# A change to a kernel

A Trainium2 kernel in raw Bass. Each change is traced through the code before it is run; then its result is given, and at the end why.

## The inputs

From the reference program:

~~~python
kernel_name = 'mk_sandwich_d1_jaxref_r8_345f2d'
~~~

The reference program's inputs, by name, type and shape:

~~~text
L0_attn_x: float32 [4, 256, 256]
L0_attn_norm_w: float32 [256]
L0_attn_in_proj_w: float32 [1024, 256]
L0_attn_conv_w: float32 [512, 1, 4]
L0_attn_conv_b: float32 [512]
L0_attn_x_proj_w: float32 [33, 512]
L0_attn_dt_w: float32 [512, 1]
L0_attn_dt_b: float32 [512]
L0_attn_A_log: float32 [512, 16]
L0_attn_D_param: float32 [512]
L0_attn_out_proj_w: float32 [256, 512]
L0_ffn_router_weight: float32 [32, 256]
L0_ffn_e_bias: float32 [32]
L0_ffn_Wg: float32 [32, 176, 256]
L0_ffn_Wu: float32 [32, 176, 256]
L0_ffn_Wd: float32 [32, 256, 176]
L0_ffn_sWg: float32 [352, 256]
L0_ffn_sWu: float32 [352, 256]
L0_ffn_sWd: float32 [256, 352]
~~~

## The kernel

This version passes the check below. Parts that the changes do not touch are left out, as marked.

~~~python
import math
from contextlib import ExitStack
import concourse.bass as bass
import numpy as np
from concourse import mybir
ALU = mybir.AluOpType
ACT = mybir.ActivationFunctionType
AX = mybir.AxisListType
F32 = mybir.dt.float32
F32R = mybir.dt.float32r
BF16 = mybir.dt.bfloat16
F16 = mybir.dt.float16
I32 = mybir.dt.int32
P = 128
BATCH, SEQ, D = 4, 256, 256
TOK = BATCH * SEQ
NT = TOK // P
HALF = 512
NH = TOK // HALF
TPH = NT // NH
KD = D // P
DI = 512
NQ = DI // P
NS = 16
KC = 4
NX = 2 * NS + 1
EPS = 1e-5
E, I, SI = 32, 176, 352
# ... lines 29 to 35 left out
LEAD = NH * NBS
HI = I // 2
GU = 2 * I
WE = KD * GU + 2 * D
HR = P // 2
HALVES = (TOK * TOPK + E * (HR - 1)) // HR
TILES = (HALVES + 1) // 2
SLOTS = TILES
AHEAD = 4
assert TILES % AHEAD == 0
ROW = D + 2 * E
EARLY_E, SECOND_E, THIRD_E = 13, 20, 28
GROUP_E = 4
XG, YB, WBUF = 4, 4, 4
BIG = 1.5 * 2 ** 23
BOUNDED = "DVE takes the minimum with the last expert, and a sum of zeros and ones is not negative"
TILE_WORK = XG * ROW + 2 * KD * P + 4 * I + 4 * P + YB * D + 4 * SLOTS + YB
NOWHERE = 2.0 ** 20
LOW = TOPK // 2
YROWS = TOK * TOPK
# ... lines 56 to 67 stand in the diff
OFF_CONV = OFF_NW + KD
OFF_CB = OFF_CONV + NQ * KC
OFF_XP = OFF_CB + NQ
OFF_DTW = OFF_XP + NQ * NX
OFF_DTB = OFF_DTW + NQ
OFF_AL = OFF_DTB + NQ
OFF_DP = OFF_AL + NQ * NS
OFF_RW = OFF_DP + NQ
OFF_TOK = OFF_RW + KD * E
OFF_LANE64 = OFF_TOK + NT
OFF_IOTA = OFF_LANE64 + 1
OFF_EPS = OFF_IOTA + 2
NPAR = OFF_EPS + 1
UNITS = NS * NQ
def turned(u):
    return u % 2 == 0 and u < UNITS - 2
def turned_upto(u):
    return sum(turned(v) for v in range(u + 1))
def direct_upto(u):
    return u + 1 - turned_upto(u)
# ... lines 88 to 98 left out
def build(nc, x, w_in, params, w_out, e_bias, w_shared, w_exp, ident_d, sel_row_d, sel_c_d, sums_d, iotas_d, out):
    with ExitStack() as ctx:
        def sb(name, shape, dt=F32):
            return ctx.enter_context(nc.sbuf_tensor(name, shape, dt))
        def sem(name):
            return ctx.enter_context(nc.semaphore(name))
        x_sb = sb("x_sb", [P, NT, D])
        x1 = sb("x1", [P, NT, D])
        par = sb("par", [P, NPAR])
# ... lines 108 to 119 left out
        with ExitStack() as early:
# ... lines 121 to 123 left out
            cacc = sbe("cacc", [P, 2, TOK])
            win = sbe("win", [P, KD, 2 * DI])
            gap = 2 * NS // 4 * TOK - (NT * D + 2 * TOK + KD * 2 * DI)
            sbe("gap", [P, gap])
            xnh = sbe("xnh", [P, KD, TOK], F32R)
            xnl = sbe("xnl", [P, KD, TOK], F32R)
            winh = sbe("winh", [P, KD, 2 * DI], F32R)
            winl = sbe("winl", [P, KD, 2 * DI], F32R)
        with ExitStack() as scanning:
            def sbs(name, shape, dt=F32):
                return scanning.enter_context(nc.sbuf_tensor(name, shape, dt))
            bbc = sbs("bbc", [P, NS, TOK])
            xs = sbs("xs", [NX, TOK])
            xdt = sbs("xdt", [P, TOK])
            c3 = sbs("c3", [3 * 2 * NS, TOK], BF16)
            sp_abs = sbs("sp_abs", [P, TOK])
            sp_exp = sbs("sp_exp", [P, TOK])
            sp_w = sbs("sp_w", [P, TOK])
            sp_relu = sbs("sp_relu", [P, TOK])
            dt = sbs("dt", [P, 2, TOK])
            dtu = sbs("dtu", [P, 2, TOK])
            dbu = sbs("dbu", [P, 4, TOK])
            with ExitStack() as splitting:
                cmid = splitting.enter_context(nc.sbuf_tensor("cmid", [2 * NS, TOK], BF16))
                cres = splitting.enter_context(nc.sbuf_tensor("cres", [2 * NS, 2, TOK], F32))
            hs = sbs("hs", [P, 4, TOK])
            token_c = sbs("token_c", [P, NT, NS])
# ... lines 151 to 153 left out
            xc = sbs("xc", [P, NQ, TOK])
            sz = sbs("sz", [P, NQ, TOK])
            hct = sbs("hct", [P, 2, TOK])
        with ExitStack() as routing:
# ... lines 158 to 161 left out
            scoresT = sbr("scoresT", [E, TOK])
            xn2 = sbr("xn2", [P, NT, D])
            xfh = sbr("xfh", [P, KD, TOK], F32R)
            xfl = sbr("xfl", [P, KD, TOK], F32R)
# ... lines 166 to 169 left out
            sg = sbr("sg", [P, 2, HALF])
            hbuf = sbr("hbuf", [P, 2, HALF])
            hh = sbr("hh", [P, 2, HALF], F32R)
            hl = sbr("hl", [P, 2, HALF], F32R)
            sumsT = sbr("sumsT", [P, KD, TOK])
            used = EARLY_E * WE + 3 * RING * WB + TOK + NT * D + 2 * KD * TOK + 2 * KD * E + 8 * HALF + KD * TOK
# ... lines 176 to 189 left out
        selrow = token_c[0:NX, :, :].rearrange("p t n -> p (t n)")
# ... lines 191 to 209 left out
        ps = ctx.enter_context(nc.psum_tensor("ps", [P, 8, HALF], F32))
        def pair(k):
            return ps[:, 2 * k:2 * k + 2, :].rearrange("p a b -> p (a b)")
        rows_d = nc.dram_tensor("token_rows", [TOK, ROW], F32, kind="Internal").ap()
        y_d = nc.dram_tensor("expert_rows", [YROWS, D], F32, kind="Internal").ap()
        b_scratch = nc.dram_tensor("b_scratch", [NX, TOK], F32, kind="Internal").ap()
        s_x = [sem(f"x_loaded{g}") for g in range(NH)]
        s_par = sem("params_loaded")
        s_id = sem("ident_loaded")
        s_win = [sem(f"w_in_loaded{g}") for g in range(2)]
        s_wout = sem("w_out_loaded")
        s_sel = sem("selectors_loaded")
        s_bw = sem("b_rows_stored")
        s_bbc = [sem(f"b_broadcast{k}") for k in range(len(B_PIECES))]
        s_out = sem("out_stored")
        dve_step = sem("dve_step")
        s_var = sem("variance_ready")
        s_sd = sem("deviation_ready")
        s_x1 = sem("x1_ready")
        s_xn = sem("xn_ready")
        s_tp = sem("transposed")
        s_xnh = sem("xn_high_ready")
# ... lines 232 to 241 stand in the diff
        s_dtb = sem("dt_row_broadcast")
        s_xdt = sem("xdt_ready")
        s_c3 = sem("c_parts_ready")
        s_a = sem("a_ready")
        s_ea = sem("exp_a_log_ready")
# ... lines 247 to 253 stand in the diff
        s_da = sem("decay_ready")
        s_dbu0 = sem("first_dbu_ready")
        s_dbu = sem("dbu_ready")
        s_scan = sem("scan_done")
        s_cb = sem("c_broadcast_done")
        s_hc = sem("hc_ready")
        s_ctp = sem("c_transposed")
        s_tr = sem("h_turned")
        s_ev = sem("h_turned_times_c")
        s_y = sem("y_added")
        s_yz = sem("yz_ready")
        s_o = sem("out_proj_done")
        s_r = sem("last_residual_sum_ready")
        s_sd2 = sem("deviation2_ready")
        s_sd3 = sem("deviation3_ready")
        s_var2 = sem("variance2_ready")
        s_var3 = sem("variance3_ready")
        s_xf = sem("xf_ready")
        s_tp2 = sem("xf_transposed")
# ... lines 273 to 336 left out
        def _(sp):
            xt = x.rearrange("b s d -> (b s) d").rearrange("(t p) d -> p t d", p=P)
            def load_x(g):
                sp.dma_start(x_sb[:, g * TPH:(g + 1) * TPH, :], xt[:, g * TPH:(g + 1) * TPH, :]).then_inc(s_x[g], 16)
            def load_w_in(g):
                sp.dma_start(win[:, :, g * DI:(g + 1) * DI], w_in[:, :, g * DI:(g + 1) * DI]).then_inc(s_win[g], 16)
            load_x(0)
            sp.dma_start(idn[:], ident_d).then_inc(s_id, 16)
            sp.dma_start(par[:], params).then_inc(s_par, 16)
            load_x(1)
            load_w_in(0)
            load_w_in(1)
            sp.dma_start(selrow, sel_row_d).then_inc(s_sel, 16)
            sp.dma_start(selc[:], sel_c_d).then_inc(s_sel, 16)
            sp.dma_start(wout[:], w_out).then_inc(s_wout, 16)
            sp.dma_start(eb[:], e_bias.rearrange("(a e) -> a e", a=1).to_broadcast([P, E])).then_inc(s_wout, 16)
            for h in range(NH):
                sp.wait_ge(s_xs[h], 1)
            sp.dma_start(b_scratch, xs[:]).then_inc(s_bw, 16)
            sp.wait_ge(s_bw, 16)
# ... lines 357 to 363 stand in the diff
                    sp.dma_start(xdt[:], b_scratch[NX - 1:NX, :].to_broadcast([P, TOK])).then_inc(s_xdt, 16)
            sp.dma_start(csum[:], sums_d).then_inc(s_con, 16)
            sp.wait_ge(s_dbu, NS * NQ - 1)
            sp.wait_ge(s_scan, NS * NQ - 1)
            for b in range(RING):
                sp.dma_start(wraw[:, b, :], w_shared[b]).then_inc(s_wld[b], 16)
            def load_expert(e):
                sp.dma_start(wexp[:, e * WE:(e + 1) * WE], w_exp[e]).then_inc(s_wx[e // GROUP_E], 16)
            for e in range(EARLY_E):
                load_expert(e)
            sp.wait_ge(s_yz, NQ + 1)
            sp.wait_ge(s_o, NT)
            sp.dma_start(iotas[:], iotas_d).then_inc(s_con, 16)
            sp.wait_ge(s_wl, NBS)
            load_expert(EARLY_E)
            sp.wait_ge(s_u, LEAD)
            sp.wait_ge(s_rows, 32)
            for e in range(EARLY_E + 1, SECOND_E):
                load_expert(e)
            sp.wait_ge(s_d, LEAD)
            sp.wait_ge(s_tx, 3)
            for e in range(SECOND_E, THIRD_E):
                load_expert(e)
            sp.wait_ge(s_tp3, NT)
            for e in range(THIRD_E, E):
                load_expert(e)
            for k in range(YB):
                sp.wait_ge(s_sca[k], 16 * ((TILES - k + YB - 1) // YB))
            sp.wait_ge(s_dn, TILES)
            yt = y_d.rearrange("(p t k) d -> p t k d", p=P, t=NT)
            for t in range(NT):
                sp.dma_start(yall[:, t, 0:LOW, :], yt[:, t, 0:LOW, :]).then_inc(s_fl[t], 16)
            ot = out.rearrange("b s d -> (b s) d").rearrange("(t p) d -> p t d", p=P)
            for t in range(NT - 1):
                sp.wait_ge(s_fin, t + 1)
                sp.dma_start(ot[:, t, :], x1[:, t, :]).then_inc(s_out, 16)
            sp.wait_ge(s_lf, 1)
            sp.dma_start(ot[:, NT - 1, :], more[:, NT - 1, :]).then_inc(s_out, 16)
            sp.wait_ge(s_out, 16 * NT)
        @block.tensor
        def _(pe):
            def keep_warm(n, bank, moving, cols):
                for _ in range(n):
                    mm = nc.tensor.matmul(ps[:, bank, 0:cols], idn[:], moving, start=True, stop=True)
                return mm
            pe.wait_ge(s_id, 16)
            keep_warm(WARM_START, 7, idn[:], P)
            for g in range(NH):
                if g:
                    keep_warm(WARM_BETWEEN, 7, idn[:], P)
                for t in range(g * TPH, (g + 1) * TPH):
                    pe.wait_ge(s_xn, t + 1)
                    for k in range(KD):
                        mm = nc.tensor.transpose(ps[:, 2 * g + k, (t % TPH) * P:(t % TPH + 1) * P],
                                                 xn[:, t, k * P:(k + 1) * P], idn[:])
                mm.then_inc(s_tp, 1)
            keep_warm(WARM_IN_PROJ, 7, idn[:], P)
            def in_proj(j):
                slot = IN_SLOT[j]
                rows = slice(j * P, (j + 1) * P)
                for h in range(NH):
                    cols = slice(h * HALF, (h + 1) * HALF)
                    for n, (w, r) in enumerate(((winh, xnh), (winh, xnl), (winl, xnh))):
                        for k in range(KD):
                            if j == 0 and n == 0:
                                pe.wait_ge(s_xnh, KD * h + k + 1)
                            if j == 0 and n == 1:
                                pe.wait_ge(s_xnl, KD * h + k + 1)
                            if j == 0 and n == 2:
# ... lines 433 to 470 stand in the diff
                for t in range(NT):
                    mm = nc.tensor.transpose(ps[:, 7, t * NX:(t + 1) * NX], xs[:, t * P:(t + 1) * P], idn[0:NX, 0:NX])
                mm.then_inc(s_ctp, 1)
            def c_bcast(u):
                for h in range(NH):
                    if turned(u - 1):
                        pe.wait_ge(s_ev, 2 * turned_upto(u - 1) - 1 + h)
                    else:
                        pe.wait_ge(s_hc, direct_upto(u - 1))
                    mm = nc.tensor.matmul(ps[:, 4 + h, :], selc[:, u % NS, :], c3[:, h * HALF:(h + 1) * HALF], start=True,
                                          stop=True)
                mm.then_inc(s_cb, 1)
            def y_skip(q, piece):
                cols = slice(piece * QUARTER, (piece + 1) * QUARTER)
                nc.tensor.matmul(pair(3)[:, cols], ddiag[:, q, :], xc[:, q, cols], start=False, stop=False,
                                 skip_group_check=True)
            def y_add(u):
                pe.wait_ge(s_hc, direct_upto(u))
                for h in range(NH):
                    mm = nc.tensor.matmul(ps[:, 6 + h, :], idn[:], hs[:, u % 4, h * HALF:(h + 1) * HALF],
                                          start=False, stop=(u % NS == NS - 1), skip_group_check=True)
                mm.then_inc(s_y, 1)
            def turn_h(u):
                pe.wait_ge(s_scan, u + 1)
                if u:
                    pe.wait_ge(s_hc, direct_upto(u - 1))
                for t in range(NT):
                    mm = nc.tensor.transpose(ps[:, 4 + t // TPH, t % TPH * P:(t % TPH + 1) * P],
                                             hs[:, u % 4, t * P:(t + 1) * P], idn[:])
                    if t % TPH == TPH - 1:
                        mm.then_inc(s_tr, 1)
            def y_add_turned(u):
                if u % NS == 0 and u:
                    pe.wait_ge(s_yz, u // NS)
                for t in range(NT):
                    if t % TPH == 0:
                        pe.wait_ge(s_ev, 2 * turned_upto(u) - 1 + t // TPH)
                    mm = nc.tensor.matmul(ps[:, 6 + t // TPH, t % TPH * P:(t % TPH + 1) * P],
# ... lines 509 to 519 stand in the diff
            pe.wait_ge(s_dd, 1)
            for u in range(1, UNITS - 3, 2):
                if u % NS == NS - 1:
                    y_add(u)
                    turn_h(u + 1)
                else:
                    turn_h(u + 1)
                    y_add(u)
                if u % NS in (3, 5, 7, 9):
                    y_skip(u // NS, (u % NS - 3) // 2)
                c_bcast(u + 2)
                y_add_turned(u + 1)
            c_bcast(UNITS - 2)
            y_add(UNITS - 3)
            c_bcast(UNITS - 1)
            y_add(UNITS - 2)
            def out_proj(t, blocks):
                for q in blocks:
                    mm = nc.tensor.matmul(ps[:, t, 0:D], sz[:, q, t * P:(t + 1) * P], wout[:, q, :],
                                          start=(q == 0), stop=(q == NQ - 1))
                return mm
            def y_add_half(h):
                pe.wait_ge(s_hc, direct_upto(UNITS - 1) + h)
                nc.tensor.matmul(ps[:, 6 + h, :], idn[:], hs[:, 3, h * HALF:(h + 1) * HALF], start=False, stop=True,
# ... lines 544 to 565 left out
            def from_parts(dst, high, low, cols, x_wait=None):
                parts = [(w, xfh, k) for k in range(KD) for w in (high, low)] + [(high, xfl, k) for k in range(KD)]
                for n, (w, r, k) in enumerate(parts):
# ... lines 569 to 572 left out
                    mm = nc.tensor.matmul(dst, w[k], r[:, k, cols], start=(n == 0), stop=(n == len(parts) - 1),
                                          skip_group_check=True)
                return mm
            def logits(h):
                pe.wait_ge(s_xl, KD * (h + 1))
                pe.wait_ge(s_rwl, 1)
                from_parts(ps[0:E, LOGIT_BANK[h], :], [rwh[:, k, :] for k in range(KD)], [rwl[:, k, :] for k in range(KD)],
                           slice(h * HALF, (h + 1) * HALF)).then_inc(s_lg, 1)
            def transpose_scores():
                pe.wait_ge(s_sc, NH)
# ... lines 583 to 598 left out
            def slot_tokens():
                first = (NT + 1) * E
                for t in range(NT):
# ... lines 602 to 605 left out
                    for k in range(TOPK):
                        mm = nc.tensor.matmul(ps[:, ROUTER_BANK, first:first + SLOTS], lo[:, k, :], hi[:, k, :],
# ... lines 608 to 610 left out
                    keep_warm(WARM_STEP, GATE_BANK[0], idn[:], P)
# ... lines 612 to 617 left out
            def three(dst, w_cols, rhs_h, rhs_l, slot, start, stop):
                for n, (w, r) in enumerate(((wh, rhs_h), (wh, rhs_l), (wl, rhs_h))):
                    mm = nc.tensor.matmul(dst, w[:, slot, w_cols], r, start=(start and n == 0), stop=(stop and n == 2),
                                          skip_group_check=True)
                return mm
            def gate_up(half, par2, slot, b, step, up_bank, up_wait, first=False, x_wait=None, between=None):
                cols = slice(half * HALF, (half + 1) * HALF)
                pe.wait_ge(s_wl, b + 1)
                if not first:
                    pe.wait_ge(s_sg, step - 1)
                def weights(w, which):
                    return [w[:, slot, (which * KD + k) * P:(which * KD + k + 1) * P] for k in range(KD)]
                from_parts(ps[:, GATE_BANK[par2], :], weights(wh, 0), weights(wl, 0), cols, x_wait).then_inc(s_g, 1)
# ... lines 631 to 634 left out
                from_parts(ps[:, up_bank, :], weights(wh, 1), weights(wl, 1), cols).then_inc(s_u, 1)
            def down(half, par2, slot, steps, first, last):
                pe.wait_ge(s_hl, steps)
                for dblk in range(KD):
                    mm = three(ps[:, 2 * dblk + half, :], slice(2 * KD * P + dblk * P, 2 * KD * P + (dblk + 1) * P),
                               hh[:, par2, :], hl[:, par2, :], slot, first, last)
# ... lines 641 to 644 left out
            keep_warm(WARM_BETWEEN, 1, idn[:], P)
# ... lines 646 to 672 left out
            keep_warm(WARM_INDEX, GATE_BANK[0], idn[:], P)
# ... lines 674 to 676 left out
            keep_warm(WARM_TILES, GATE_BANK[0], idn[:], P)
# ... lines 678 to 685 left out
            def tile_gate_up(j, at):
# ... lines 687 to 692 left out
                for k in range(KD):
                    for h in range(2):
                        mm = nc.tensor.matmul(ps[h * HR:(h + 1) * HR, GUB[j % 2], 0:GU],
                                              xt[:, j % 2, k * P + h * HR:k * P + (h + 1) * HR],
# ... lines 697 to 707 left out
            def tile_down(j, at):
# ... lines 709 to 711 left out
                for k in range(2):
                    for h in range(2):
                        mm = nc.tensor.matmul(ps[h * HR:(h + 1) * HR, YBB[j % 2], 0:D],
                                              hT[0:HI, j % 2, k * P + h * HR:k * P + (h + 1) * HR],
# ... lines 716 to 746 left out
                                 skip_group_check=True).then_inc(s_fs, 1)
        @block.scalar
        def _(act):
            def deviations_x(g):
                ts = slice(g * TPH, (g + 1) * TPH)
                act.wait_ge(s_var, g + 1)
                nc.scalar.activation(sdv[:, ts, :], dv[:, ts, :], ACT.Sqrt).then_inc(s_sd, 1)
            def w_in_high(g):
                act.wait_ge(s_win[g], 16)
                nc.scalar.copy(winh[:, :, g * DI:(g + 1) * DI], win[:, :, g * DI:(g + 1) * DI]).then_inc(s_winh, 1)
            def xn_high(g):
                act.wait_ge(s_tp, g + 1)
                for k in range(KD):
                    nc.scalar.activation(xnh[:, k, g * HALF:(g + 1) * HALF], ps[:, 2 * g + k, :], ACT.Copy,
                                         scale=par[:, OFF_NW + k:OFF_NW + k + 1]).then_inc(s_xnh, 1)
            deviations_x(0)
            w_in_high(0)
            deviations_x(1)
            act.wait_ge(s_par, 16)
# ... lines 766 to 788 stand in the diff
                        act.wait_ge(s_dt, q)
                        act.wait_ge(s_xdt, 16)
                    nc.scalar.activation(sp_abs[:], row, ACT.Abs, scale=sc, bias=bi).then_inc(act_sp, 1)
                if 1 in steps:
                    act.wait_ge(act_sp, n + 1)
                    nc.scalar.activation(sp_exp[:], sp_abs[:], ACT.Exp, scale=-1.0).then_inc(act_sp, 1)
                if 2 in steps:
                    act.wait_ge(act_sp, n + 2)
                    nc.scalar.activation(sp_w[:], sp_exp[:], ACT.Identity, bias=1.0).then_inc(act_sp, 1)
                if 3 in steps:
                    nc.scalar.activation(sp_relu[:], row, ACT.Relu, scale=sc, bias=bi).then_inc(act_sp, 1)
                if 4 in steps:
                    act.wait_ge(act_sp, n + 3)
                    nc.scalar.activation(sp_abs[:], sp_w[:], ACT.Ln).then_inc(act_sp, 1)
                if 5 in steps:
                    act.wait_ge(act_sp, n + 5)
                    nc.scalar.activation(sp_w[:], sp_w[:], ACT.Identity, scale=-1.0, bias=1.0).then_inc(act_sp, 1)
            first_tap(0)
# ... lines 807 to 828 stand in the diff
                if u % NS == 0:
                    act.wait_ge(s_dt, q + 1)
                if u >= 2:
                    act.wait_ge(s_scan, u - 1)
                dst = pair(u % 2).rearrange("p (b s) -> p b s", b=BATCH)[:, :, 1:SEQ]
                src = dt[:, q % 2, :].rearrange("p (b s) -> p b s", b=BATCH)[:, :, 1:SEQ]
                nc.scalar.activation(dst, src, ACT.Exp, scale=a_sb[:, u:u + 1]).then_inc(s_da, 1)
            def turned_times_c(u):
                if u >= 4:
                    act.wait_ge(s_y, u - 3)
                for t in range(NT):
                    if t % TPH == 0:
                        act.wait_ge(s_tr, 2 * turned_upto(u) - 1 + t // TPH)
                    ins = nc.scalar.activation(hct[:, u // 2 % 2, t * P:(t + 1) * P],
                                               ps[:, 4 + t // TPH, t % TPH * P:(t % TPH + 1) * P], ACT.Copy,
                                               scale=token_c[:, t, u % NS:u % NS + 1])
                    if t % TPH == TPH - 1:
# ... lines 846 to 853 stand in the diff
                if block_of < NQ:
                    softplus(block_of, steps)
                decay(u + 3)
                if u + 4 < UNITS:
                    decay(u + 4)
            def w_high(slot, wait_load, wait_down):
                act.wait_ge(s_wld[slot], wait_load)
                if wait_down is not None:
                    act.wait_ge(s_d, wait_down)
                nc.scalar.copy(wh[:, slot, :], wraw[:, slot, :]).then_inc(s_wh, 1)
            def deviation(g, s_v, s_dev):
                ts = slice(g * TPH, (g + 1) * TPH)
                act.wait_ge(s_v, g + 1)
                nc.scalar.activation(sd[:, ts], mv[:, ts, 1], ACT.Sqrt).then_inc(s_dev, 1)
            def x_high(g):
                act.wait_ge(s_tp2, g + 1)
                for k in range(KD):
                    nc.scalar.copy(xfh[:, k, g * HALF:(g + 1) * HALF], ps[:, 2 * k + g, :]).then_inc(s_xh, 1)
            def silu_gate(par2, step, first=False):
                act.wait_ge(s_g, step + 1)
                if not first:
                    act.wait_ge(s_h, step - 1)
                nc.scalar.activation(sg[:, par2, :], ps[:, GATE_BANK[par2], :], ACT.Silu).then_inc(s_sg, 1)
            def h_high(par2, step, first=False):
                act.wait_ge(s_h, step + 1)
                if not first:
                    act.wait_ge(s_d, step - 1)
                nc.scalar.copy(hh[:, par2, :], hbuf[:, par2, :]).then_inc(s_hh, 1)
# ... lines 882 to 884 left out
            nc.scalar.copy(rwh[:], par[:, OFF_RW:OFF_RW + KD * E].rearrange("p (k e) -> p k e", k=KD)).then_inc(s_rwh, 1)
# ... lines 886 to 890 left out
            def store_rows(g):
                ts = slice(g * TPH, (g + 1) * TPH)
                act.wait_ge(s_xf, TPH * (g + 1))
                nc.scalar.dma_start(rows_t[:, ts, 0:D], xn2[:, ts, :]).then_inc(s_rows, 16)
            def copy_sums(h):
                act.wait_ge(s_d, NBS * (h + 1))
                for k in range(KD):
                    nc.scalar.copy(sumsT[:, k, h * HALF:(h + 1) * HALF], ps[:, 2 * k + h, :]).then_inc(s_acc, 1)
            def shared_out(h):
                for t in range(h * TPH, (h + 1) * TPH):
                    bank, col = 2 * (t % TPH // 2) + h, t % 2 * D
                    act.wait_ge(s_tp3, t // 2 * 2 + 2)
                    nc.scalar.copy(x1[:, t, :], ps[:, bank, col:col + D]).then_inc(s_ysh, 1)
            store_rows(0)
            for i in range(LEAD):
# ... lines 906 to 911 left out
                if i == NBS - 1:
                    for h in range(NH):
                        act.wait_ge(s_lg, h + 1)
                        nc.scalar.activation(scoresT[:, h * HALF:(h + 1) * HALF], ps[0:E, LOGIT_BANK[h], :],
                                             ACT.Sigmoid).then_inc(s_sc, 1)
                    store_rows(1)
                if i == NBS:
                    act.wait_ge(s_scT, 1)
                    nc.scalar.copy(scores, ps[:, ROUTER_BANK, 0:NT * E]).then_inc(s_scc, 1)
# ... lines 921 to 926 left out
            def token_one_hots(t):
# ... lines 928 to 930 left out
                nc.scalar.activation(hit[:, t % 2, :], hi1[:, t % 2, :], ACT.Copy,
                                     scale=par[:, OFF_TOK + t:OFF_TOK + t + 1]).then_inc(s_hit, 1)
# ... lines 933 to 937 left out
            def copy_rows(j):
# ... lines 939 to 941 left out
                nc.scalar.copy(xt[:, j % 2, :], ps[:, XTB[j % 2], 0:KD * P]).then_inc(s_xt, 1)
            def tile_silu(j):
# ... lines 944 to 946 left out
                nc.scalar.activation(sgt[:, j % 2, :], ps[:, GUB[j % 2], 0:I], ACT.Silu).then_inc(s_sgt, 1)
            def copy_weights(j, at):
# ... lines 949 to 952 left out
                nc.scalar.copy(second[:, j % WBUF, :], wexp[:, bass.ds(at, WE)]).then_inc(s_sec, 1)
# ... lines 954 to 970 left out
            def expert_norm(t):
                act.wait_ge(s_nmr, t + 1)
                nc.scalar.activation(x1[:, t, :], x1[:, t, :], ACT.Identity, scale=rstd[:, t:t + 1],
                                     bias=nmr[:, t:t + 1]).then_inc(s_nrm, 1)
            nc.scalar.preload_act_table_set("sqrt_and_others")
# ... lines 976 to 981 left out
            for t in range(NT):
                act.wait_ge(s_var4, t + 1)
                nc.scalar.activation(sd[:, t:t + 1], mv[:, t, 1:2], ACT.Sqrt,
                                     bias=par[:, OFF_EPS:OFF_EPS + 1]).then_inc(s_sd4, 1)
# ... lines 986 to 988 left out
        def _(pool):
            for g in range(2):
                rows = slice(g * DI, (g + 1) * DI)
# ... lines 992 to 998 left out
            for q in range(NQ):
                last = nc.gpsimd.tensor_scalar(ddiag[:, q, :], idn[:], par[:, OFF_DP + q:OFF_DP + q + 1], None, ALU.mult)
# ... lines 1001 to 1005 left out
            def make_dtu(q):
# ... lines 1007 to 1009 left out
                nc.gpsimd.tensor_tensor(dtu[:, q % 2, :], dt[:, q % 2, :], xc[:, q, :], ALU.mult).then_inc(s_dtu, 1)
# ... lines 1011 to 1043 left out
            def w_low_pool(slot, b):
                pool.wait_ge(s_wh, b + 1)
                nc.gpsimd.tensor_tensor(wl[:, slot, :], wraw[:, slot, :], wh[:, slot, :].bitcast(F32),
# ... lines 1047 to 1050 left out
            nc.gpsimd.tensor_tensor(rwl[:], par[:, OFF_RW:OFF_RW + KD * E].rearrange("p (k e) -> p k e", k=KD),
                                    rwh[:].bitcast(F32), ALU.subtract).then_inc(s_rwl, 1)
            def low(par2, step, first):
                pool.wait_ge(s_hh, step + 1)
                if not first:
# ... lines 1056 to 1097 left out
        def _(dve):
            count = [0]
            def after(ins):
                count[0] += 1
                ins.then_inc(dve_step, 1)
                dve.wait_ge(dve_step, count[0])
            def aggregate(g, s_ready):
# ... lines 1105 to 1107 left out
                ts = slice(g * TPH, (g + 1) * TPH)
# ... lines 1109 to 1114 left out
            def inverse(g, s_dev):
                ts = slice(g * TPH, (g + 1) * TPH)
# ... lines 1117 to 1120 left out
            def both_norms(g):
                ts = slice(g * TPH, (g + 1) * TPH)
# ... lines 1123 to 1126 left out
                for t in range(g * TPH, (g + 1) * TPH):
                    last = nc.vector.bn_aggr(mv[:, t, :], stats[:, t, :])
                after(last)
                after(nc.vector.tensor_scalar(dv[:, ts, 0], mv[:, ts, 1], EPS, None, ALU.add))
                nc.vector.scalar_tensor_tensor(out=dv[:, ts, 1], in0=dv[:, ts, 0], scalar=EPS, in1=mv[:, ts, 1],
                                               op0=ALU.mult, op1=ALU.add).then_inc(s_var, 1)
                dve.wait_ge(s_sd, g + 1)
                after(nc.vector.reciprocal(rdv[:, ts, :], sdv[:, ts, :]))
                for t in range(g * TPH, (g + 1) * TPH):
                    nc.vector.tensor_scalar(xn[:, t, :], x_sb[:, t, :], mv[:, t, 0:1], rdv[:, t, 1:2], ALU.subtract,
                                            ALU.mult).then_inc(s_xn, 1)
            def xn_low(g):
                dve.wait_ge(s_par, 16)
                for k in range(KD):
                    cols, nw = slice(g * HALF, (g + 1) * HALF), par[:, OFF_NW + k:OFF_NW + k + 1]
                    dve.wait_ge(s_xnh, KD * g + k + 1)
                    nc.vector.scalar_tensor_tensor(out=xnl[:, k, cols], in0=ps[:, 2 * g + k, :], scalar=nw,
                                                   in1=xnh[:, k, cols].bitcast(F32), op0=ALU.mult,
                                                   op1=ALU.subtract).then_inc(s_xnl, 1)
            both_norms(0)
# ... lines 1147 to 1157 stand in the diff
                                                         in1=acc[:, :, shift:SEQ], op0=ALU.mult, op1=ALU.add)
# ... lines 1159 to 1167 stand in the diff
            after(nc.vector.tensor_tensor(cres[:, 0, :], xs[0:2 * NS, :], c3[0:2 * NS, :], ALU.subtract))
            after(nc.vector.tensor_copy(cmid[:], cres[:, 0, :]))
            after(nc.vector.tensor_tensor(cres[:, 1, :], cres[:, 0, :], cmid[:], ALU.subtract))
            nc.vector.tensor_copy(c3[2 * NS:4 * NS, :], cmid[:])
            nc.vector.tensor_copy(c3[4 * NS:6 * NS, :], cres[:, 1, :]).then_inc(s_c3, 1)
            dve.wait_ge(s_ea, 1)
            nc.vector.tensor_scalar(a_sb[:], a_sb[:], -1.0, None, ALU.mult).then_inc(s_a, 1)
            def correction(q):
                dve.wait_ge(act_sp, 3)
                nc.vector.scalar_tensor_tensor(out=sp_exp[:], in0=sp_w[:], scalar=1.0, in1=sp_exp[:],
                                               op0=ALU.subtract, op1=ALU.subtract).then_inc(s_cor, 1)
            def corrected(q):
                dve.wait_ge(act_sp, 4)
                dve.wait_ge(s_cor, 2 * q + 1)
                nc.vector.tensor_tensor(sp_relu[:], sp_relu[:], sp_exp[:], ALU.subtract).then_inc(s_cor, 1)
            def make_dt(q):
                dve.wait_ge(act_sp, 5 * q + 5)
                dve.wait_ge(s_cor, 2 * q + 2)
                nc.vector.tensor_tensor(dt[:, q % 2, :], sp_relu[:], sp_abs[:], ALU.add).then_inc(s_dt, 1)
            def scan(u):
# ... lines 1188 to 1190 left out
                else:
                    dve.wait_ge(s_dbu0, 1)
                if u >= 4:
                    if turned(u - 4):
                        dve.wait_ge(s_tr, 2 * turned_upto(u - 4))
                    else:
                        dve.wait_ge(s_y, u - 3)
                nc.vector.tensor_tensor_scan(hs[:, u % 4, :], pair(u % 2), dbu[:, u % 4, :], 0.0,
                                             ALU.mult, ALU.add).then_inc(s_scan, 1)
            def times_c(u):
                dve.wait_ge(s_scan, u + 1)
                dve.wait_ge(s_cb, direct_upto(u))
                nc.vector.tensor_tensor(hs[:, u % 4, :], hs[:, u % 4, :], pair(2), ALU.mult).then_inc(s_hc, 1)
            def gate_y(q):
                dve.wait_ge(s_y, NS * (q + 1))
                nc.vector.tensor_tensor(sz[:, q, :], pair(3), sz[:, q, :], ALU.mult).then_inc(s_yz, 1)
            correction(0)
            corrected(0)
            make_dt(0)
            dve.wait_ge(s_dt, 1)
# ... lines 1211 to 1217 stand in the diff
            nc.vector.tensor_tensor(dbu[:, 0, :], dtu[:, 0, :], bbc[:, 0, :], ALU.mult).then_inc(s_dbu0, 1)
            dve.wait_ge(s_c3, 1)
            for u in range(UNITS):
                scan(u)
                if u and not turned(u - 1):
                    times_c(u - 1)
                if u % NS == 1 and u > 1:
                    gate_y(u // NS - 1)
            for h in range(NH):
                cols = slice(h * HALF, (h + 1) * HALF)
                dve.wait_ge(s_scan, NS * NQ)
                dve.wait_ge(s_cb, direct_upto(UNITS - 1))
                nc.vector.tensor_tensor(hs[:, 3, cols], hs[:, 3, cols], ps[:, 4 + h, :], ALU.mult).then_inc(s_hc, 1)
            def gate_last(h):
                cols = slice(h * HALF, (h + 1) * HALF)
                dve.wait_ge(s_y, NS * NQ + h)
                nc.vector.tensor_tensor(sz[:, NQ - 1, cols], ps[:, 6 + h, :], sz[:, NQ - 1, cols],
                                        ALU.mult).then_inc(s_yz, 1)
            gate_last(0)
            def resid(t):
# ... lines 1238 to 1252 left out
            def x_low(g):
                for k in range(KD):
                    cols = slice(g * HALF, (g + 1) * HALF)
                    dve.wait_ge(s_xh, KD * g + k + 1)
                    nc.vector.tensor_tensor(xfl[:, k, cols], ps[:, 2 * k + g, :], xfh[:, k, cols].bitcast(F32),
# ... lines 1258 to 1301 left out
            def v(slot, part):
                return rt[:, slot, part * W:(part + 1) * W].rearrange("p (t g) -> p t g", t=NT)
# ... lines 1304 to 1348 left out
            nc.vector.tensor_scalar(cwd[:, :, E:2 * E], r3(rt[:, 8, :]), par[:, OFF_LANE64:OFF_LANE64 + 1], None,
# ... lines 1350 to 1355 left out
            after(nc.vector.tensor_scalar(tiles, count_ps, HR / 2 - 0.5, 1.0 / HR, ALU.add, ALU.mult))
# ... lines 1357 to 1360 left out
            after(nc.vector.tensor_scalar(base, base, float(HR), 1.0, ALU.mult, ALU.add))
# ... lines 1362 to 1373 left out
            def one_hot(dst, first, n, values):
                src = iotas[:, first * TOPK:(first + n) * TOPK].rearrange("p (s k) -> p s k", k=TOPK)
# ... lines 1376 to 1378 left out
            for t in range(NT):
                if t >= 2:
                    dve.wait_ge(s_ohm, t - 1)
                ks = slice(t * TOPK, (t + 1) * TOPK)
                one_hot(hi1[:, t % 2, :], P, SLOTS, hi8[:, ks]).then_inc(s_ohi, 1)
                one_hot(lo1[:, t % 2, :], 0, P, lo8[:, ks]).then_inc(s_oh, 1)
            for h in range(2):
                last = nc.vector.tensor_scalar(ct[0:SLOTS, 5 + h, :], upto[0:SLOTS, :],
                                               par[0:SLOTS, OFF_IOTA + h:OFF_IOTA + h + 1], None, ALU.is_le)
# ... lines 1388 to 1399 left out
            def gated(j, halves):
# ... lines 1401 to 1404 left out
                for h, e in enumerate(halves):
                    rows = slice(h * HR, (h + 1) * HR)
# ... lines 1407 to 1410 left out
            def destinations(j, halves):
                if j >= YB:
                    dve.wait_ge(s_sca[j % YB], 16 * (j // YB))
                for h, e in enumerate(halves):
                    rows = slice(h * HR, (h + 1) * HR)
# ... lines 1416 to 1474 left out
def kernel(**inputs):
# ... lines 1476 to 1482 left out
    params = np.concatenate([
        rows(a("attn_norm_w"), KD).reshape(P, -1),
        rows(a("attn_conv_w").reshape(DI, KC), NQ).reshape(P, -1),
# ... lines 1486 to 1511 left out
    sel_row = np.zeros((NX, P), np.float32)
    sel_row[NX - 1] = 1
# ... lines 1514 to 1533 left out
    aps.append(nc.dram_tensor("out", (BATCH, SEQ, D), F32, kind="ExternalOutput").ap())
    build(nc, *aps)
    return run(nc, [arrays], core_ids=[0]).results[0]["out"]
~~~

## The check

Each version is built for the chip and then run in the instruction-level simulator with its race detector on. The run must end, and the outputs must be finite and agree with the reference within bounds. A version can fail by a data race, a semaphore race, a deadlock, NaN or inf, wrong values, a read of memory that it has not written, or a refusal by the build. The simulator fills memory that was never written with NaN and refuses most reads of bytes that still belong to an earlier tile.

## Change 1, to the kernel above

~~~diff
--- before.py
+++ after.py
@@ -56,12 +56,11 @@
 GATE_BANK, UP_BANK = (4, 7), (5, 6)
 ROUTER_BANK = UP_BANK[1]
 LOGIT_BANK = (ROUTER_BANK, 1)
-IN_ORDER = (0, 1, 2, 4, 3, 5, 6, 7)
-IN_SLOT = (2, 3, 0, 2, 1, 0, 3, 2)
+IN_SLOT = (2, 3, 0, 2, 1, 1, 3, 2)
 XP_BANK = 2
 B_PIECES = ((0, 1), (1, 4), (4, 8), (8, 16))
 QUARTER = TOK // 4
-WARM_START, WARM_BETWEEN, WARM_IN_PROJ, WARM_SOFTPLUS, WARM_SCAN = 6, 8, 4, 5, 5
+WARM_START, WARM_BETWEEN, WARM_IN_PROJ, WARM_SCAN = 6, 8, 4, 6
 WARM_INDEX, WARM_STEP, WARM_TILES = 8, 2, 12
 MARK, NO_SCORE = -3.0e38, 3.0e38
 OFF_NW = 0
@@ -232,10 +231,10 @@
         s_xnl = sem("xn_low_ready")
         s_winh = sem("w_in_high_ready")
         s_winl = sem("w_in_low_ready")
-        s_inp = sem("in_proj_done")
-        s_tap = sem("first_tap_ready")
-        s_conv = sem("conv_ready")
-        s_xc = sem("xc_ready")
+        s_inp = sem("in_proj_halves_done")
+        s_tap = sem("first_tap_halves_ready")
+        s_conv = sem("conv_halves_ready")
+        s_xc = sem("xc_halves_ready")
         s_z = sem("silu_z_ready")
         s_xp = [sem(f"x_proj_done{h}") for h in range(NH)]
         s_xs = [sem(f"xs_ready{h}") for h in range(NH)]
@@ -247,7 +246,6 @@
         s_zero = sem("first_columns_zeroed")
         act_sp = sem("softplus_step")
         s_cor = sem("softplus_correction_ready")
-        s_warm = sem("decay_banks_free")
         s_dt = sem("dt_ready")
         s_dtu = sem("dtu_ready")
         s_dd = sem("d_diagonal_ready")
@@ -357,7 +355,7 @@
             sp.wait_ge(s_winl, 2)
             for k, (a, b) in enumerate(B_PIECES):
                 if a == NS // 2:
-                    sp.wait_ge(s_inp, 2 * NQ)
+                    sp.wait_ge(s_inp, NH * 2 * NQ)
                 src = b_scratch[a:b, :].rearrange("(a n) t -> a n t", a=1).to_broadcast([P, b - a, TOK])
                 sp.dma_start(bbc[:, a:b, :], src).then_inc(s_bbc[k], 16)
                 if a == 1:
@@ -433,38 +431,38 @@
                                 pe.wait_ge(s_winl, 1)
                             mm = nc.tensor.matmul(ps[:, 2 * slot + h, :], w[:, k, rows], r[:, k, cols],
                                                   start=(k == 0 and n == 0), stop=(k == KD - 1 and n == 2))
-                mm.then_inc(s_inp, 1)
-            def x_proj(j):
-                pe.wait_ge(s_xc, j + 1)
-                for h in range(NH):
+                    mm.then_inc(s_inp, 1)
+            def x_proj(j, halves=range(NH)):
+                for h in halves:
+                    pe.wait_ge(s_xc, NH * j + (h if j == NQ - 1 else 1) + 1)
                     mm = nc.tensor.matmul(ps[h * HR:h * HR + NX, XP_BANK, :], par[:, OFF_XP + j * NX:OFF_XP + (j + 1) * NX],
                                           xc[:, j, h * HALF:(h + 1) * HALF], start=(j == 0), stop=(j == NQ - 1),
                                           skip_group_check=True)
                     if j == NQ - 1:
                         mm.then_inc(s_xp[h], 1)
+            def dt_row(h):
+                pe.wait_ge(s_xs[h], 1)
+                nc.tensor.matmul(ps[:, h, :], selrow, xs[:, h * HALF:(h + 1) * HALF], start=True, stop=True).then_inc(s_dtb, 1)
             pe.wait_ge(s_winh, 1)
             pe.wait_ge(s_par, 16)
             for j in range(NQ - 1):
                 in_proj(j)
+            pe.wait_ge(s_conv, NH)
+            in_proj(3)
+            x_proj(0)
             pe.wait_ge(s_winl, 2)
             in_proj(NQ)
-            pe.wait_ge(s_conv, 1)
-            in_proj(3)
             pe.wait_ge(s_z, 1)
-            x_proj(0)
             x_proj(1)
-            pe.wait_ge(s_conv, 3)
+            x_proj(2)
+            x_proj(3, [0])
+            x_proj(3, [1])
+            pe.wait_ge(s_sel, 32)
+            dt_row(0)
+            dt_row(1)
             in_proj(NQ + 1)
-            x_proj(2)
-            x_proj(3)
-            pe.wait_ge(s_sel, 32)
-            for h in range(NH):
-                pe.wait_ge(s_xs[h], 1)
-            for h in range(NH):
-                mm = nc.tensor.matmul(ps[:, 2 + h, :], selrow, xs[:, h * HALF:(h + 1) * HALF], start=True, stop=True)
-            mm.then_inc(s_dtb, 1)
             in_proj(NQ + 2)
-            pe.wait_ge(s_conv, NQ)
+            pe.wait_ge(s_conv, NH * NQ)
             in_proj(NQ + 3)
             def c_turned():
                 pe.wait_ge(s_z, 3)
@@ -509,11 +507,10 @@
                                           hct[:, u // 2 % 2, t * P:(t + 1) * P], idn[:],
                                           start=(u % NS == 0 and t % TPH == 0), stop=False, skip_group_check=True)
                 mm.then_inc(s_y, 1)
-            keep_warm(WARM_SOFTPLUS, 0, xc[:, 0, 0:HALF], HALF).then_inc(s_warm, 1)
             c_turned()
+            keep_warm(WARM_SCAN, 6, xc[:, 0, 0:HALF], HALF)
             pe.wait_ge(s_z, NQ)
             pe.wait_ge(s_c3, 1)
-            keep_warm(WARM_SCAN, 6, xc[:, 0, 0:HALF], HALF)
             turn_h(0)
             c_bcast(1)
             y_add_turned(0)
@@ -766,23 +763,30 @@
             xn_high(0)
             xn_high(1)
             w_in_high(1)
+            nc.scalar.preload_act_table_set("silu_and_others")
             def first_tap(j):
                 slot = IN_SLOT[j]
-                act.wait_ge(s_inp, IN_ORDER.index(j) + 1)
-                if j >= 2:
-                    act.wait_ge(s_xc, j - 1)
-                nc.scalar.activation(cacc[:, j % 2, :], pair(slot), ACT.Identity,
-                                     scale=par[:, OFF_CONV + j * KC + KC - 1:OFF_CONV + j * KC + KC],
-                                     bias=par[:, OFF_CB + j:OFF_CB + j + 1]).then_inc(s_tap, 1)
+                for h in range(NH):
+                    cols = slice(h * HALF, (h + 1) * HALF)
+                    act.wait_ge(s_inp, NH * j + h + 1)
+                    if j >= 2:
+                        act.wait_ge(s_xc, NH * (j - 1))
+                    nc.scalar.activation(cacc[:, j % 2, cols], ps[:, 2 * slot + h, :], ACT.Identity,
+                                         scale=par[:, OFF_CONV + j * KC + KC - 1:OFF_CONV + j * KC + KC],
+                                         bias=par[:, OFF_CB + j:OFF_CB + j + 1]).then_inc(s_tap, 1)
             def silu_xc(j):
-                act.wait_ge(s_conv, j + 1)
-                nc.scalar.activation(xc[:, j, :], cacc[:, j % 2, :], ACT.Silu).then_inc(s_xc, 1)
+                act.wait_ge(s_conv, NH * (j + 1))
+                nc.scalar.activation(xc[:, j, :], cacc[:, j % 2, :], ACT.Silu).then_inc(s_xc, NH)
+            def silu_xc_half(j, h):
+                cols = slice(h * HALF, (h + 1) * HALF)
+                act.wait_ge(s_conv, NH * j + h + 1)
+                nc.scalar.activation(xc[:, j, cols], cacc[:, j % 2, cols], ACT.Silu).then_inc(s_xc, 1)
             def silu_z(j):
-                act.wait_ge(s_inp, IN_ORDER.index(NQ + j) + 1)
+                act.wait_ge(s_inp, NH * (NQ + j + 1))
                 nc.scalar.activation(sz[:, j, :], pair(IN_SLOT[NQ + j]), ACT.Silu).then_inc(s_z, 1)
             def softplus(q, steps=range(5)):
                 sc, bi = par[:, OFF_DTW + q:OFF_DTW + q + 1], par[:, OFF_DTB + q:OFF_DTB + q + 1]
-                row = xdt[:] if q else pair(1)
+                row = xdt[:] if q else pair(0)
                 n = softplus_steps(q)
                 if 0 in steps:
                     if q:
@@ -807,22 +811,21 @@
             first_tap(1)
             silu_xc(0)
             first_tap(2)
-            silu_z(0)
             silu_xc(1)
             first_tap(3)
+            silu_z(0)
             silu_xc(2)
-            silu_xc(3)
-            silu_z(1)
-            act.wait_ge(s_xp[0], 1)
-            nc.scalar.copy(xs[:, 0:HALF], ps[0:NX, XP_BANK, :]).then_inc(s_xs[0], 1)
+            silu_xc_half(3, 0)
+            silu_xc_half(3, 1)
+            act.wait_ge(s_xp[1], 1)
+            nc.scalar.copy(xs[:, HALF:TOK], ps[HR:HR + NX, XP_BANK, :]).then_inc(s_xs[1], 1)
             nc.scalar.preload_act_table_set("natural_log_exp_and_others")
             nc.scalar.activation(a_sb[:], par[:, OFF_AL:OFF_AL + NQ * NS], ACT.Exp).then_inc(s_ea, 1)
-            act.wait_ge(s_dtb, 1)
+            act.wait_ge(s_dtb, NH)
             softplus(0)
+            silu_z(1)
             silu_z(2)
             silu_z(3)
-            act.wait_ge(s_ctp, 1)
-            nc.scalar.copy(token_c[:], ps[:, 7, 0:NT * NX].rearrange("p (t n) -> p t n", t=NT)[:, :, NS:2 * NS])
             nc.scalar.preload_act_table_set("natural_log_exp_and_others")
             def decay(u):
                 q = u // NS
@@ -846,8 +849,11 @@
                         ins.then_inc(s_ev, 1)
             act.wait_ge(s_zero, 1)
             act.wait_ge(s_a, 1)
-            for u in range(3):
-                decay(u)
+            decay(0)
+            decay(1)
+            act.wait_ge(s_ctp, 1)
+            nc.scalar.copy(token_c[:], ps[:, 7, 0:NT * NX].rearrange("p (t n) -> p t n", t=NT)[:, :, NS:2 * NS])
+            decay(2)
             for u in range(0, UNITS - 2, 2):
                 turned_times_c(u)
                 block_of, steps = softplus_at(u)
@@ -1147,11 +1153,12 @@
             both_norms(1)
             xn_low(0)
             xn_low(1)
-            for j in range(NQ):
-                slot = IN_SLOT[j]
-                xi = pair(slot).rearrange("p (b s) -> p b s", b=BATCH)
-                acc = cacc[:, j % 2, :].rearrange("p (b s) -> p b s", b=BATCH)
-                dve.wait_ge(s_tap, j + 1)
+            def conv(j, first, count):
+                cols = slice(first * HALF, (first + count) * HALF)
+                nb = count * BATCH // NH
+                xi = pair(IN_SLOT[j])[:, cols].rearrange("p (b s) -> p b s", b=nb)
+                acc = cacc[:, j % 2, cols].rearrange("p (b s) -> p b s", b=nb)
+                dve.wait_ge(s_tap, NH * j + first + count)
                 for shift in range(1, KC):
                     w = par[:, OFF_CONV + j * KC + KC - 1 - shift:OFF_CONV + j * KC + KC - shift]
                     ins = nc.vector.scalar_tensor_tensor(out=acc[:, :, shift:SEQ], in0=xi[:, :, 0:SEQ - shift], scalar=w,
@@ -1159,9 +1166,15 @@
                     if shift < KC - 1:
                         after(ins)
                     else:
-                        ins.then_inc(s_conv, 1)
-            dve.wait_ge(s_xp[1], 1)
-            nc.vector.tensor_copy(xs[:, HALF:TOK], ps[HR:HR + NX, XP_BANK, :]).then_inc(s_xs[1], 1)
+                        ins.then_inc(s_conv, count)
+            conv(0, 0, 1)
+            conv(0, 1, 1)
+            conv(1, 0, NH)
+            conv(2, 0, NH)
+            conv(3, 0, 1)
+            conv(3, 1, 1)
+            dve.wait_ge(s_xp[0], 1)
+            nc.vector.tensor_copy(xs[:, 0:HALF], ps[0:NX, XP_BANK, :]).then_inc(s_xs[0], 1)
             for h in range(NH):
                 dve.wait_ge(s_xs[h], 1)
             after(nc.vector.tensor_copy(c3[0:2 * NS, :], xs[0:2 * NS, :]))
@@ -1211,7 +1224,6 @@
             nc.vector.tensor_tensor(dtu[:, 0, :], dt[:, 0, :], xc[:, 0, :], ALU.mult).then_inc(s_dtu, 1)
             dve.wait_ge(s_z, 2)
             dve.wait_ge(act_sp, 5)
-            dve.wait_ge(s_warm, 1)
             nc.vector.memset(ps[:, 0:4, :].rearrange("p a (b s) -> p (a b) s", s=SEQ)[:, :, 0:1], 0.0).then_inc(s_zero, 1)
             dve.wait_ge(s_bbc[0], 16)
             dve.wait_ge(s_dtu, 1)
~~~

### Trace

1. The diff in order.
 - Constants: `IN_ORDER` goes; `IN_SLOT` becomes `(2, 3, 0, 2, 1, 1, 3, 2)`, so entry 5 moves from pair 0 to pair 1. `WARM_SOFTPLUS` goes, `WARM_SCAN` becomes 6.
 - Semaphores: `s_inp`, `s_tap`, `s_conv`, `s_xc` now count halves; `s_warm` goes.
 - SP: the `s_inp` wait becomes `NH * 2 * NQ` = 16.
 - PE: `s_inp` per half; `x_proj` takes halves; new `dt_row` writes banks 0 and 1; the order of `in_proj` and `x_proj` changes (banks 0-7, `XP_BANK` = 2).
 - PE: the softplus warm loop goes and the scan warm loop moves up.
 - ACT: half-wise `first_tap`, `silu_xc_half`, softplus row from `pair(0)`, swapped `xs` halves, a moved `silu_z(1)`, a moved `token_c` copy.
 - DVE: `conv(j, first, count)`; `xs` half 0 copied here; the `s_warm` wait goes.

2. Bank map of the projections, from `ps[:, 2 * slot + h, :]`: j=0 takes banks 4,5; j=1 takes 6,7; j=2 takes 0,1; j=3 takes 4,5; j=4 takes 2,3; j=5 takes 2,3; j=6 takes 6,7; j=7 takes 4,5. `x_proj` takes bank 2, partitions 0-32 for h=0 and 64-96 for h=1 (`NX` = 33, `HR` = 64).

3. Semaphore counts. `in_proj` gives `s_inp` 2 per block, in issue order 0,1,2,3,4,5,6,7, so natural order replaces `IN_ORDER`. `first_tap(0)` waits 1 then 2; `first_tap(3)` waits 7 then 8; `silu_z(0)` waits `NH * (NQ + j + 1)` = 10; `silu_z(3)` waits 16. All match. `s_tap`: `conv(0, 0, 1)` waits 1, `conv(0, 1, 1)` waits 2, `conv(1, 0, NH)` waits 4, `conv(3, 0, 1)` waits 7, `conv(3, 1, 1)` waits 8. `s_conv` ends at 1+1+2+2+1+1 = 8 = `NH * NQ`. `s_xc`: 2, 4, 6, then 7, 8 by halves. `x_proj(0)` waits 2, `x_proj(1)` 4, `x_proj(2)` 6, `x_proj(3, [0])` 7, `x_proj(3, [1])` 8. The counts close.

4. Can the new order deadlock? PE: in_proj 0,1,2, then `s_conv` >= 2. ACT gives both taps of j=0 and DVE convolves them without needing later PE work. in_proj(3) follows; `x_proj(0)` needs `silu_xc(0)`, which comes after `first_tap(1)`, and that needs `s_inp` 3 and 4, already issued. in_proj(4) follows; `pe.wait_ge(s_z, 1)` needs `silu_z(0)`, placed after `first_tap(3)`, which needs `s_inp` 8 and `s_xc` 4 from the earlier `silu_xc(1)`. No cycle.

5. Half-wise taps and convolution on the same pair. ACT reads bank 4 and DVE later reads bank 4 only after `s_tap`; in the meantime PE writes bank 5, a different bank. `xi` for `conv(0, 1, 1)` has columns 512-1023, `nb = 1 * 4 // 2` = 2, s = 256: 512 columns. `first_tap(2)` reuses `cacc[:, 0]` only after `s_xc` >= 2, and `silu_xc(0)` increments by 2. This closes.

6. The reuse of bank 2. The printed PE order is now `in_proj(3)`, `x_proj(0)`, `pe.wait_ge(s_winl, 2)`, `in_proj(NQ)`, `pe.wait_ge(s_z, 1)`, `x_proj(1)`. Does in_proj(4) touch the accumulator of `x_proj`? `IN_SLOT[4]` = 1, so h=0 writes `ps[:, 2, :]`, all 128 partitions and 512 columns, which is exactly `XP_BANK`. Its first matmul has `start=(k == 0 and n == 0)`, true.
 The Trainium skill's PSUM page states that a first matmul with the flag clears the written bits of the whole bank on the quadrants it covers and overwrites the data. Partitions 0-32 and 64-96 of bank 2, holding the partial sums of `x_proj(0)`, are replaced by the z projection of block 4, first half.

7. What follows in bank 2. `x_proj(1)` uses `start=(j == 0)`, false, so it adds where bits are set. They are set over all 512 columns after in_proj(4). The sum read out is therefore z(4) rows 0-32, or rows 64-96 for the second half, plus the parts of blocks 1, 2 and 3. The term of block 0 is gone.
 Before the change, `in_proj(NQ)` came first and `pe.wait_ge(s_z, 1)` preceded `x_proj(0)`, so the accumulation started in a bank already drained. Does anything later recompute block 0? The printed calls are `x_proj(1)`, `x_proj(2)`, `x_proj(3, [0])`, `x_proj(3, [1])`, none with j=0. The loss stays.

8. Does the race detector see it instead? Both writers are on the PE queue, and matmuls start and complete in program order according to the Trainium skill's TensorE page. `silu_z(0)` reads pair 1 between in_proj(4) and `x_proj(1)`, held by `s_inp` 10 and `s_z` 1. No unordered pair arises. The `x_proj` matmuls carry `skip_group_check=True`, and in_proj(4) starts and stops a group of its own, so the printed lines show no refusal by a group check.

9. How far the damage goes. `xs` gets the wrong rows: dt row (`NX - 1`), B rows (stored to `b_scratch` and broadcast) and C rows (`c3`, `token_c`). z values of an RMS-normed projection replace the whole contribution of one of four blocks. dt goes through the softplus, which remains finite through `Abs`, `Exp` of a negative and `Ln`. The scan with an `Exp` decay stays finite. The result is finite but different; the residual and the routing downstream carry the difference.

10. Remaining places. `dt_row` writes banks 0,1 after `x_proj(2)` waited `s_xc` 6, so conv(2) had finished. in_proj(5) writes banks 2,3 after both `s_xs` waits, so both copies of bank 2 have been read, and `s_z` 1 covers bank 3. The DVE copy of partitions 0-32 can meet `x_proj(3, [1])` writing 64-96: different quadrants, allowed by the PSUM page. in_proj(7) waits `s_conv` 8.

11. The zeroing of banks 0-3 waits `s_z` 2 and `act_sp` 5, which cover the readers in pairs 1 and 0. With the warm loop in bank 0 removed, `s_warm` has no writer to guard. The moved warm loop uses bank 6 after `c_turned` has waited `s_z` 3, so `silu_z(2)` has read it. The `token_c` copy overwrites `selrow` after `s_ctp`, which PE increments after the `dt_row` matmuls. All close.

12. Weighing. The only fault found is certain on every schedule: in_proj(4) restarts bank 2 in the middle of the `x_proj` accumulation. It is ordered, finite and reaches the output through dt, B and C. The forecast is wrong values.

Verdict before the run: it gives wrong values (chance of passing: 3 in 100).

### Result

The version failed with a data race.

~~~text
RaceCondition: Single-core race (core 0)
READ(token_c) without proper synchronization with prior op WRITE(token_c) which is Activation instruction #35, but this READ is only synchronized with Activation instructions through #33.
Prior Instruction I-5332 : ACT TensorCopy wait:S[c_transposed]>=1 out=[dt.float32@token_c_set:[[128, 128], [1, 128]]] in=[dt.float32@ps_set+3600:[[4096, 128], [33, 8], [1, 16]]] 
Current Instruction I-5336 : ACT Activation wait:S[h_turned]>=1 out=[dt.float32@hct_set:[[2048, 128], [1, 128]]] in=[dt.float32@ps_set+2048:[[4096, 128], [1, 128]], 0, dt.float32@token_c_set:[[128, 128], [1, 1]], 0] func=ActivationFunctionType.Copy 
~~~

## Trying a fix

The write of `token_c`, I-5332, is Activation instruction #35; the read, I-5336, in `turned_times_c(0)`, is ordered only after #33. Its wait on `s_tr` leads back through `turn_h(0)` and `s_scan` to the first scan and so, likely, to `decay(0)`. The change moved the copy from before `decay(0)` to after `decay(1)`, outside that chain; ACT queue order alone does not protect the read. The copy needs its own completion count, waited on before the first turned step. Moving it back would also do, but a semaphore keeps the new order and replaces the removed `s_warm`. Separately, steps 6 and 7 hold: `in_proj(NQ)` overwrites bank 2 after `x_proj(0)`. That call must follow the wait for `s_z` 1.

~~~diff
--- before.py
+++ after.py
@@ -247,4 +247,5 @@
         act_sp = sem("softplus_step")
         s_cor = sem("softplus_correction_ready")
+        s_tc = sem("token_c_ready")
         s_dt = sem("dt_ready")
         s_dtu = sem("dtu_ready")
@@ -450,8 +451,8 @@
             pe.wait_ge(s_conv, NH)
             in_proj(3)
-            x_proj(0)
             pe.wait_ge(s_winl, 2)
             in_proj(NQ)
             pe.wait_ge(s_z, 1)
+            x_proj(0)
             x_proj(1)
             x_proj(2)
@@ -853,6 +854,7 @@
             decay(1)
             act.wait_ge(s_ctp, 1)
-            nc.scalar.copy(token_c[:], ps[:, 7, 0:NT * NX].rearrange("p (t n) -> p t n", t=NT)[:, :, NS:2 * NS])
+            nc.scalar.copy(token_c[:], ps[:, 7, 0:NT * NX].rearrange("p (t n) -> p t n", t=NT)[:, :, NS:2 * NS]).then_inc(s_tc, 1)
             decay(2)
+            act.wait_ge(s_tc, 1)
             for u in range(0, UNITS - 2, 2):
                 turned_times_c(u)
~~~

The wait for `s_tc` 1 orders every later read of `token_c` after the copy, whose own wait on `s_ctp` needs nothing after it on ACT. `x_proj(0)` now starts bank 2 after `silu_z(0)` drained it, and `silu_z(0)` needs only `s_inp` 10, so no cycle arises. The semaphore total equals that before the change. The remaining risk is a later fault that the first race hid, perhaps in left-out lines; a pass is likely. Chance of passing: 87 in 100.

The patched version passed the check.

The pass confirms that no race is reported once both hunks are in; it was not run on a chip. The `s_tc` hunk cures the race. No run tested the `x_proj(0)` hunk alone; it gives up that call's place before `in_proj(NQ)`. "needs only `s_inp` 10" is its own wait: `silu_z(0)` also queues behind `first_tap(3)`. Copying before `decay(0)` would also mend the race. The link to `decay(0)` guesses at a left-out line.

## Why change 1 failed

Issue order on ScalarE alone does not order a compute write before a compute read; the message shows it for this pair. The Trainium skill's VectorE page agrees for adjacent ops, including a stale ScalarE `scale` operand. Before the change the copy preceded all decays, so the reader's chain likely reached past it. Here `decay(2)` intervenes, and that page measures one intervening op as enough on DVE only, so harm on a chip is unclear.

The trace in hindsight. Step 11 went wrong. It closed "The `token_c` copy overwrites `selrow` after `s_ctp`", which settles only the overwrite of the old bytes. It never asked what orders the new bytes before `scale=token_c[:, t, u % NS:u % NS + 1]`. The printed lines showed that the copy had no `then_inc`, and that `s_tr` 1 hangs on `s_scan` 1, which came after no printed wait on the copy.

Steps 6 and 7 stand by the code: in_proj(4) writes banks 2 and 3 between `x_proj(0)` and `x_proj(1)`. The run stopped at the race, so the wrong values never showed. Step 12 listed the bank 2 restart as the only fault found. Step 11's gap had left the race out, so the forecast of wrong values did not match the run.

To carry over. When a copy moves past instructions on its own engine, trace each reader's wait back to a specific instruction and check that this one is the copy itself or a compute instruction or an explicit drain issued after it on that engine. If not, give the copy a completion count that the reader waits for, or, where that instruction is a compute instruction or an explicit drain on the copy's engine, move the copy back ahead of it.
